# A change to a kernel

A Trainium2 kernel in raw Bass. Each change is traced through the code before it is run; then its result is given, and at the end why.

## The inputs

From the reference program:

~~~python
kernel_name = 'mk_seq_postln_d1_jaxref_r4_864b27'
_drawn_inputs = setup_inputs
def setup_inputs(seed: int=0):
    np.random.seed(seed)
    _w = jnp.asarray
    def _L0_attn_setup():
        import jax, jax.numpy as jnp
        import numpy as np
        B, L, DM = (4, 512, 256)
        key = jax.random.key(seed)
        ks = jax.random.split(key, 13)
        n = lambda k, shape, s=1.0: jax.random.normal(k, shape, dtype=jnp.float32) * s
        W_SCALE = 0.02
        K_SCALE = 0.02
        return {'u': n(ks[0], (B, L, DM)), 'Wq': n(ks[1], (DM, DM), W_SCALE), 'bq': n(ks[2], (DM,), W_SCALE), 'Wk': n(ks[3], (DM, DM), W_SCALE), 'bk': n(ks[4], (DM,), W_SCALE), 'Wv': n(ks[5], (DM, DM), W_SCALE), 'bv': n(ks[6], (DM,), W_SCALE), 'k_kernel': n(ks[7], (DM, L), K_SCALE), 'k_D': n(ks[8], (DM,)), 'ssm_kernel': n(ks[9], (DM, L), K_SCALE), 'D': n(ks[10], (DM,)), 'Wo': n(ks[11], (DM, DM), W_SCALE), 'bo': n(ks[12], (DM,), W_SCALE)}
    _L0_attn_in = _L0_attn_setup()
    def _L0_ffn_setup():
        import jax, jax.numpy as jnp
        import numpy as np
        import math
        BETA = 0.9
        THRESHOLD = 1.0
        NUM_STEPS = 5
        ALPHA = 2.0
        @jax.custom_vjp
        def spike_fn(u):
            return (u > 0).astype(u.dtype)
        def _spike_fwd(u):
            return (spike_fn(u), u)
        def _spike_bwd(u, g):
            s = jnp.pi / 2.0 * ALPHA * u
            return (g * (ALPHA / 2.0) / (1.0 + s * s),)
        spike_fn.defvjp(_spike_fwd, _spike_bwd)
        key = jax.random.key(seed)
        k1, k2, k3 = jax.random.split(key, 3)
        n_embd = 256
        x = jax.random.normal(k1, (4, 512, n_embd), dtype=jnp.float32)
        W_fc = jax.random.normal(k2, (4 * n_embd, n_embd), dtype=jnp.float32) / math.sqrt(n_embd)
        W_proj = jax.random.normal(k3, (n_embd, 4 * n_embd), dtype=jnp.float32) / math.sqrt(4 * n_embd)
        return {'x': x, 'W_fc': W_fc, 'W_proj': W_proj}
    _L0_ffn_in = _L0_ffn_setup()
    _d = {'L0_attn_u': _L0_attn_in['u'], 'L0_attn_Wq': _L0_attn_in['Wq'], 'L0_attn_bq': _L0_attn_in['bq'], 'L0_attn_Wk': _L0_attn_in['Wk'], 'L0_attn_bk': _L0_attn_in['bk'], 'L0_attn_Wv': _L0_attn_in['Wv'], 'L0_attn_bv': _L0_attn_in['bv'], 'L0_attn_k_kernel': _L0_attn_in['k_kernel'], 'L0_attn_k_D': _L0_attn_in['k_D'], 'L0_attn_ssm_kernel': _L0_attn_in['ssm_kernel'], 'L0_attn_D': _L0_attn_in['D'], 'L0_attn_Wo': _L0_attn_in['Wo'], 'L0_attn_bo': _L0_attn_in['bo'], 'L0_ffn_W_fc': _L0_ffn_in['W_fc'], 'L0_ffn_W_proj': _L0_ffn_in['W_proj']}
    _x0 = _d['L0_attn_u']
    _d['L0_attn_u'] = jax.random.normal(jax.random.fold_in(jax.random.key(seed), 1), (16, 512, 256), dtype=_x0.dtype)
    del _x0
    return _d
def setup_inputs(seed=0):
    import zlib
    import numpy as np
    out = dict(_drawn_inputs(seed))
    spreads = {}
    factors = {'L0_attn_bq': 8.0,
     'L0_attn_bk': 8.0,
     'L0_attn_bv': 8.0,
     'L0_attn_k_kernel': 5.25,
     'L0_attn_k_D': 2.704,
     'L0_attn_ssm_kernel': 5.227}
    for name, (base, spread) in spreads.items():
        noise = np.random.default_rng([zlib.crc32(name.encode()), seed]).standard_normal(out[name].shape)
        drawn = base * np.exp(spread * noise) if base else spread * noise
        out[name] = jnp.asarray(drawn.astype(out[name].dtype))
    for name, factor in factors.items():
        out[name] = (out[name] * factor).astype(out[name].dtype)
    return out
~~~

## The kernel

This version passes the check below. Parts that the changes do not touch are left out, as marked.

~~~python
from contextlib import ExitStack
import concourse.bass as bass
from concourse import mybir
ALU = mybir.AluOpType
ACT = mybir.ActivationFunctionType
F32 = mybir.dt.float32
F16 = mybir.dt.float16
BF16 = mybir.dt.bfloat16
I32 = mybir.dt.int32
AX = mybir.AxisListType
P = 128
B, L, D, F = 16, 512, 256, 1024
NI = L // P
DT = D // P
FT = F // P
TOK = B * L
COL = NI * B
CH = 32
NC = D // CH
G = 8
GPC = CH // G
NG = D // G
HG = G // 2
HP = P // 2
ROWS = P + D * 2 * L
NU = 8
UP = TOK // NU
EPS = 1e-5
X1S = 2.0 ** 10
cW, cK1, cK2, cF, cP, cH, cLK, cLV, cBK, cBV, cL1 = range(11)
NST = 11
# ... lines 32 to 34 left out
    def spikes(bits):
        y = np.array(bits, np.int32).view(np.float32)
        mem, n = np.float32(0.0), 0
        for _ in range(5):
            reset = one if mem > one else np.float32(0.0)
            mem = np.float32(np.float32(np.float32(beta * mem) + y) - reset)
            n += bool(mem > one)
        return n
# ... lines 43 to 53 left out
def build(nc, uT, u, wcat, wk_n, wv_n, bias, bo, k1, k2, kd1, kd2, woT, wf_n, wfT, wpT, out):
    theta = spike_thresholds()
    STAIRS = 2 * len(theta)
    w16_dram = nc.dram_tensor("w16_dram", [P, NC, 2, DT * 3 * CH], F16, kind="Internal").ap()
    kpad_dram = nc.dram_tensor("kpad_dram", [2, 2, ROWS], F16, kind="Internal").ap()
    with ExitStack() as ctx:
        def sb(name, shape, dt):
            return ctx.enter_context(nc.sbuf_tensor(name, shape, dt))
        def sem(name):
            return ctx.enter_context(nc.semaphore(name))
# ... lines 64 to 81 left out
        KB = 256
        arena = sb("arena", [P, 628 * KB // 4], F32)
        at = [0]
        def part(kb, shape, dt, pattern=None, **dims):
            a = arena[:, int(at[0]):int(at[0] + kb * KB)]
            at[0] += kb * KB
            if dt != F32:
                a = a.bitcast(dt)
            return a.rearrange(pattern, **dims) if pattern else a
# ... lines 91 to 97 left out
        causal = part(0.25, None, F16)
        zeros = part(0.25, None, F16)
        bias_b = part(3, None, F32, "p (c s d) -> p c s d", c=NC, s=3)
        T = part(6 * 8, None, F16, "p (k c a n) -> p k c a n", k=6, c=HG, a=2)
# ... lines 102 to 137 left out
        ps = ctx.enter_context(nc.psum_tensor("ps", [P, 8, 512], F32))
        PA = ps[:, 0:4, :]
        PC1 = ps[:, 4:6, :]
        PC2 = ps[:, 6:8, :]
        PT = ps[:, 0:2, :]
        PW = ps[:, 2:4, :]
        PH = ps[:, 4:6, :]
        PD = ps[:, 6:8, :]
# ... lines 146 to 154 left out
        u_hi, u_lo = sem("u_hi"), sem("u_lo")
        t_in = [sem(f"t_in{n}") for n in range(6)]
        t_zero = sem("t_zero")
        c1_masked, c2_masked = sem("c1_masked"), sem("c2_masked")
        c1_copied, c2_copied = sem("c1_copied"), sem("c2_copied")
        c1_half, c2_half = sem("c1_half"), sem("c2_half")
        w16_out = sem("w16_out")
# ... lines 162 to 182 left out
        GC = G * COL
        HC = HG * COL
        ust = qy[:, :].rearrange("p (t n) -> p t n", t=DT)
        def quarter_of(a, quarter):
            return a.rearrange("p (d i b) -> p b i d", d=CH, i=NI)[:, 4 * quarter:4 * quarter + 4]
        def dense(a):
            return a.rearrange("p (b i d) -> p b i d", b=4, i=NI)
        def group_of(s):
            return (s % GPC) * GC
        def shifted(slot):
            t = T[:, slot].rearrange("p c a n -> p (c a) n")
            return t[HP:P, :, HP:L], t[0:HP, :, 0:L - HP]
        PAIR = 2 * GPC
        def phase1(eng, step):
            with eng.Fori(0, NC // 2 - 1) as pair:
                for s in range(PAIR):
                    step(s, pair * PAIR, True)
            last = (NC // 2 - 1) * PAIR
            for s in range(PAIR):
                step(s, last, s < GPC)
        @block.sync
        def _(sp):
# ... lines 205 to 212 left out
            sp.wait_ge(kpad_out, 96)
            def load_windows(conv, half, g):
                row = HG * 2 * L
                first = kpad_dram[conv, 0, P + (2 * g + half) * row:]
                slot = 4 + half if conv else g % 2 * 2 + half
                sp.dma_start(T[0:HP, slot].rearrange("p c a n -> p (c a n)"),
                             bass.AP(first.tensor, first.offset, [[ROWS - HP // 2, 2], [-1, HP // 2], [1, row]])
                             ).then_inc(t_in[slot], 16)
            def load_w(chunk, r):
                sp.dma_start(wcur[:, r].rearrange("p a t x -> p (a t x)"),
                             w16_dram[:, bass.ds(chunk, 1)].rearrange("p c a x -> p (c a x)")
                             ).then_inc(ld_wcur[r], 16)
            for conv, g in ((0, 0), (0, 1), (1, 0)):
                for half in range(2):
                    load_windows(conv, half, g)
            sp.wait_ge(w16_out, 16)
            load_w(0, 0)
            load_w(1, 1)
            for s in range(NG):
                chunk = s // GPC + 2
                if s % GPC == 0 and chunk < NC:
                    sp.wait_ge(proj, GPC * (chunk - 1))
                    load_w(chunk, chunk % 2)
                if s + 2 < NG:
                    for half in range(2):
                        sp.wait_ge(c1_half, 2 * s + half + 1)
                        load_windows(0, half, s + 2)
                if s:
                    for half in range(2):
                        sp.wait_ge(c2_half, 2 * s + half - 1)
                        load_windows(1, half, s)
                if s == NG - GPC:
                    sp.wait_ge(proj, GPC * NC)
                    sp.dma_start(wf_nat, wf_n.rearrange("(t p) n -> p t n", p=P)).then_inc(ld_f, 16)
                if s == NG - GPC + 1:
                    sp.dma_start(wf_st, wfT.rearrange("(t p) n -> p t n", p=P)).then_inc(ld_f, 16)
                if s == NG - GPC + 2:
                    sp.dma_start(wp_st, wpT.rearrange("(t p) n -> p t n", p=P)).then_inc(ld_f, 16)
            sp.dma_start(wo, woT.rearrange("(t p) n -> p t n", p=P)).then_inc(ld_wo, 16)
            sp.dma_start(bo_b[:, 0:D], bo.partition_broadcast(P)).then_inc(ld_wo, 16)
            def load_u(b, r):
                sp.dma_start(ub[:, r], u[bass.ds(b * NI, NI)].rearrange("i p n -> p i n")).then_inc(ld_t[r], 16)
            def store(b, r):
                sp.wait_ge(ob_ready, b + 1)
                sp.dma_start(out[bass.ds(b * NI, NI)].rearrange("i p n -> p i n"), ob[:, r]).then_inc(stored[r], 16)
            load_u(0, 0)
            load_u(1, 1)
            with sp.Fori(0, B // 2 - 1) as pair:
                for r in range(2):
                    b = pair * 2 + r
                    sp.wait_ge(r_ready, b + 1)
                    load_u(b + 2, r)
                    store(b, r)
            store(B - 2, 0)
            store(B - 1, 1)
            for r in range(2):
                sp.wait_ge(stored[r], 16 * (B // 2))
        @block.scalar
        def _(act):
            for c, d in enumerate((kd1, kd2)):
                act.dma_start(kd_st[:, c], d.rearrange("(t p) -> p t", p=P),
                              allow_slow_non_contiguous=True).then_inc(ld_k, 16)
            act.dma_start(bias_b.rearrange("p c s d -> p (c s d)"), bias.partition_broadcast(P)).then_inc(ld_b, 16)
            act.wait_ge(scales1, 1)
            for c in range(2):
                nc.scalar.activation(ksplit[:, c, :, 0], k_st[:, c], ACT.Copy,
                                     scale=s1[:, cK1 + c:cK1 + c + 1]).then_inc(kpad_hi, 1)
            nc.scalar.activation(w16[:, :, 0], w_st, ACT.Copy, scale=s1[:, cW:cW + 1]).then_inc(w_hi, 1)
            act.wait_ge(kpad_lo, 2)
            act.wait_ge(kpad_hi, 2)
            act.wait_ge(kpad_zero, 1)
            for copy in range(2):
                for c in range(2):
                    act.dma_start(kpad_dram[c, copy, P:].rearrange("(t p n) -> p t n", p=P, t=DT),
                                  ksplit[:, c].rearrange("p t a n -> p t (a n)")).then_inc(kpad_out, 16)
                act.dma_start(kpad_dram[:, copy, 0:P], zeros[0:2, :]).then_inc(kpad_out, 16)
            act.wait_ge(w_lo, 1)
            act.wait_ge(w_hi, 1)
            act.dma_start(w16_dram, w16).then_inc(w16_out, 16)
            act.wait_ge(scales2, 1)
            act.wait_ge(w16_out, 16)
            for n in range(NU):
                nc.scalar.activation(u16[:, 0, :, n * UP:(n + 1) * UP], ust[:, :, n * UP:(n + 1) * UP], ACT.Copy,
                                     scale=s2[:, 0:1]).then_inc(u_hi, 1)
            def k_part(quarter, r, n):
                act.wait_ge(ktmp_ready, n + 1)
                nc.scalar.activation(quarter_of(k16[:, r, 0], quarter), dense(ktmp[:, quarter % 2]), ACT.Copy
                                     ).then_inc(k_hi, 1)
            def copy_windows(g):
                for half in range(2):
                    act.wait_ge(c2_masked, 2 * g + half + 1)
                    nc.scalar.activation(*shifted(4 + half), ACT.Copy).then_inc(c2_copied, 1)
            def step(s, base, more, first=False):
                act.wait_ge(kv_ready, base + s + 1)
                nc.scalar.activation(kv16[:, s % 2, 0], vbuf[:, s // GPC, group_of(s):group_of(s) + GC], ACT.Copy
                                     ).then_inc(kv_hi, 1)
                if not first:
                    copy_windows(base + s - 1)
                if more:
                    k_part(s % GPC, (s // GPC + 1) % 2, base + s + GPC)
            act.wait_ge(kpad_out, 96)
            act.wait_ge(w_lo, 1)
            for quarter in range(GPC):
                k_part(quarter, 0, quarter)
            for s in range(PAIR):
                step(s, 0, True, s == 0)
            with act.Fori(1, NC // 2 - 1) as pair:
                for s in range(PAIR):
                    step(s, pair * PAIR, True)
            for s in range(PAIR):
                step(s, NG - PAIR, s < GPC)
            act.wait_ge(ld_f, 48)
            for t in range(FT):
                nc.scalar.activation(junk[:, t * D:(t + 1) * D], wf_nat[:, t], ACT.Square,
                                     accum_out=tmp1[:, 8 + t:9 + t]).then_inc(squares, 1)
            copy_windows(NG - 1)
            act.wait_ge(scales3, 1)
            nc.scalar.activation(wf16[:, 0], wf_st, ACT.Copy, scale=s1[:, cF:cF + 1]).then_inc(f_hi, 1)
            nc.scalar.activation(wp16[:, 0], wp_st, ACT.Copy, scale=s1[:, cP:cP + 1]).then_inc(f_hi, 1)
            def y_turn(i):
                act.wait_ge(y_turned, i + 1)
                nc.scalar.activation(yT, PT, ACT.Copy).then_inc(yT_ready, 1)
            def norm(half, i, r):
                src, dst = (rb, x1[:, r]) if half == 0 else (x2, ob[:, r])
                act.wait_ge((nm_ready, nm2_ready)[half], i + 1)
                for j in range(NI):
                    last = nc.scalar.activation(dst[:, j], src[:, j], ACT.Identity, bias=nm[:, half, j:j + 1],
                                                scale=rs[:, half, j:j + 1])
                last.then_inc((x1_ready, ob_ready)[half], 1)
            def x_turn(i, r):
                act.wait_ge(x_turned, i + 1)
                nc.scalar.activation(x16[:, r, 0], PT, ACT.Copy, scale=X1S).then_inc(x_hi, 1)
            def hidden_relu(i, f):
                act.wait_ge(up_done, i * FT + f + 1)
                if not isinstance(i, int) or i >= 1:
                    act.wait_ge(hh_ready, i * FT + f - FT + 1)
                nc.scalar.activation(rl[:, f], PH[:, f % 2], ACT.Relu, scale=al[:, 4:5]).then_inc(rl_ready, 1)
            def hidden_hi(i, f):
                act.wait_ge(hh_ready, i * FT + f + 1)
                nc.scalar.activation(h16[:, 0, f], hh[:, f % 4], ACT.Copy).then_inc(h_hi, 1)
            def body(i, r, first, last):
                if not last:
                    y_turn(i + 1)
                if not first:
                    act.wait_ge(down_done, i * 2)
                for f in range(FT + 4):
                    if f < FT:
                        hidden_relu(i, f)
                    if f >= 4:
                        hidden_hi(i, f - 4)
                if not first:
                    act_store_wait(i, r)
                    norm(1, i - 1, 1 - r)
                if not last:
                    norm(0, i + 1, 1 - r)
                    x_turn(i + 1, 1 - r)
            def act_store_wait(i, r):
                if isinstance(i, int):
                    if i >= 3:
                        act.wait_ge(stored[1 - r], 16 * ((i - 1) // 2))
                elif r == 0:
                    act.wait_ge(stored[1], (i // 2 if False else stored_turn[0]) * 16)
                else:
                    act.wait_ge(stored[0], stored_turn[1] * 16)
            stored_turn = [0, 0]
            y_turn(0)
            norm(0, 0, 0)
            x_turn(0, 0)
            body(0, 0, True, False)
            body(1, 1, False, False)
            body(2, 0, False, False)
            with act.Fori(1, B // 2 - 1) as pair:
                stored_turn[1] = pair
                body(pair * 2 + 1, 1, False, False)
                stored_turn[0] = pair
                body(pair * 2 + 2, 0, False, False)
            body(B - 1, 1, False, True)
            act.wait_ge(stored[1], 16 * (B // 2 - 1))
            norm(1, B - 1, 1)
        @block.gpsimd
        def _(pool):
            nc.gpsimd.memset(ident[:, :], 0.0).then_inc(id_zero, 1)
            nc.gpsimd.memset(zeros, 0.0).then_inc(kpad_zero, 1)
            nc.gpsimd.memset(causal, 1.0).then_inc(id_zero, 1)
            nc.gpsimd.memset(half_neg[:, :], -0.5).then_inc(id_zero, 1)
            nc.gpsimd.memset(eps[:, :], EPS).then_inc(id_zero, 1)
            pool.wait_ge(id_zero, 4)
            nc.gpsimd.affine_select(out=ident[:, :], in_=ident[:, :], compare_op=ALU.not_equal, fill=1.0,
                                    base=0, pattern=[[-1, P]], channel_multiplier=1).then_inc(id_done, 1)
            nc.gpsimd.affine_select(out=causal, in_=causal, compare_op=ALU.is_ge, fill=0.0,
                                    base=0, pattern=[[1, P]], channel_multiplier=-1).then_inc(id_done, 1)
            pool.wait_ge(st_done, 1)
            nc.gpsimd.partition_all_reduce(gm[:, 0:NST], st[:, 0:NST], P, bass.bass_isa.ReduceOp.max
# ... lines 406 to 409 left out
            def k_part(quarter, r, n):
                pool.wait_ge(k_hi, n + 1)
                nc.gpsimd.tensor_tensor(quarter_of(k16[:, r, 1], quarter), dense(ktmp[:, quarter % 2]),
                                        quarter_of(k16[:, r, 0], quarter), ALU.subtract).then_inc(k_lo, 1)
            def step(s, base, more):
                pool.wait_ge(kv_hi, base + s + 1)
                nc.gpsimd.tensor_tensor(kv16[:, s % 2, 1], vbuf[:, s // GPC, group_of(s):group_of(s) + GC],
                                        kv16[:, s % 2, 0], ALU.subtract).then_inc(kv_lo, 1)
                if more:
                    k_part(s % GPC, (s // GPC + 1) % 2, base + s + GPC)
            for quarter in range(GPC):
                k_part(quarter, 0, quarter)
            phase1(pool, step)
            pool.wait_ge(st2_done, 1)
            nc.gpsimd.partition_all_reduce(gm[:, cF:cF + 3], st[:, cF:cF + 3], P, bass.bass_isa.ReduceOp.max
                                           ).then_inc(gm2_done, 1)
            ysrc = qy[:, :].rearrange("p (d i b) -> p i d b", d=D, i=NI)
            def gather(i, r):
                if not isinstance(i, int):
                    pool.wait_ge(y_turned, i - 1)
                nc.gpsimd.tensor_copy(yst[:, r], ysrc[:, :, :, bass.ds(i, 1)].rearrange("p i d b -> p i (d b)")
                                      ).then_inc(yst_ready, 1)
            def add_bo(i, r, nth):
                pool.wait_ge(ld_t[r], 16 * nth)
                nc.gpsimd.tensor_tensor(ub[:, r], ub[:, r],
                                        bo_b[:, 0:D].unsqueeze(1).to_broadcast([P, NI, D]), ALU.add
                                        ).then_inc(ub_ready, 1)
            def h_part(i, f):
                pool.wait_ge(h_hi, i * FT + f + 1)
                nc.gpsimd.tensor_tensor(h16[:, 1, f], hh[:, f % 4], h16[:, 0, f], ALU.subtract).then_inc(h_lo, 1)
            def root(half, i):
                pool.wait_ge((r_ready, x2_ready)[half], i + 1)
                nc.gpsimd.tensor_tensor(ve[:, half], mv[:, half, :, 1], eps[:, :], ALU.add
                                        ).then_inc(ve_ready[half], 1)
                pool.wait_ge(ve_ready[half], i + 1)
                nc.gpsimd.tensor_tensor(rs[:, half], ve[:, half], half_neg[:, :], ALU.pow
                                        ).then_inc((rs_ready, rs2_ready)[half], 1)
            pool.wait_ge(ld_wo, 32)
            add_bo(0, 0, 1)
            pool.wait_ge(y_ready, NG)
            gather(0, 0)
            gather(1, 1)
            root(0, 0)
            add_bo(1, 1, 1)
            def body(i, r, nth, left):
                for f in range(FT):
                    h_part(i, f)
                if left:
                    root(0, i + 1)
                if left > 1:
                    gather(i + 2, r)
                    add_bo(i + 2, r, nth)
                root(1, i)
            with pool.Fori(0, B // 2 - 1) as pair:
                body(pair * 2, 0, pair + 2, 2)
                body(pair * 2 + 1, 1, pair + 2, 2)
            body(B - 2, 0, 0, 1)
            body(B - 1, 1, 0, 0)
        @block.tensor
        def _(pe):
            def project(quarter, r, n, pieces=None):
                if pieces is not None:
                    pe.wait_ge(u_lo, pieces)
                if not isinstance(n, int) or n >= 1:
                    pe.wait_ge(proj_read, n)
                for b in range(4 * quarter, 4 * quarter + 4):
# ... lines 476 to 485 left out
                last.then_inc(proj, 1)
            def convolve(conv, out, data, s, nth, done):
                for half in range(2):
                    pe.wait_ge((c1_copied, c2_copied)[conv], 2 * nth + half - 1)
                    for c in range(HG):
                        ch = half * HG + c
                        k = 0
                        for delta in range(NI):
# ... lines 494 to 505 left out
            def conv1(s, g, k_ready):
                pe.wait_ge(k_lo, k_ready)
                if not isinstance(g, int) or g >= 2:
                    pe.wait_ge(kv_ready, g - 1)
                convolve(0, PC1[:, s % 2], lambda a, ch: k16[:, s // GPC, a,
                                                             group_of(s) + ch * COL:group_of(s) + (ch + 1) * COL],
                         s, g + 1, c1_half)
            def conv2(s, g):
                pe.wait_ge(kv_lo, g + 1)
                if not isinstance(g, int) or g >= 2:
                    pe.wait_ge(y_ready, g - 1)
                convolve(1, PC2[:, s % 2], lambda a, ch: kv16[:, s % 2, a, ch * COL:(ch + 1) * COL],
                         s, g + 1, c2_half)
            def step(s, base, more, first=False):
                g = base + s
                conv1(s, g, base + (s // GPC + 1) * GPC)
                if more:
                    if s % GPC == 0:
                        pe.wait_ge(ld_wcur[(s // GPC + 1) % 2], (chunk_reg[0] + s // GPC + 1) * 16)
                    project(s % GPC, (s // GPC + 1) % 2, g + GPC)
                if not first:
                    conv2((s - 1) % PAIR, g - 1)
# ... lines 528 to 538 left out
            def turn(src, done):
                for i in range(NI):
                    for t in range(DT):
                        last = nc.tensor.transpose(PT[:, t, i * P:(i + 1) * P], src[:, i, t * P:(t + 1) * P],
                                                   ident[:, :])
                last.then_inc(done, 1)
            def turn_y(i, r):
                pe.wait_ge(yst_ready, i + 1)
                if not isinstance(i, int) or i >= 1:
                    pe.wait_ge(x_lo, i)
                    pe.wait_ge(x_hi, i)
                turn(yst[:, r], y_turned)
            def project_out(i):
                pe.wait_ge(yT_ready, i + 1)
                if not isinstance(i, int) or i >= 1:
                    pe.wait_ge(r_ready, i)
                for j in range(NI):
                    for t in range(DT):
                        last = nc.tensor.matmul(PW[:, j // 2, (j % 2) * D:(j % 2 + 1) * D], yT[:, t, j * P:(j + 1) * P],
                                                wo[:, t], start=(t == 0), stop=(t == DT - 1))
                last.then_inc(wo_done, 1)
            def turn_x(i, r):
                pe.wait_ge(x1_ready, i + 1)
                turn(x1[:, r], x_turned)
            def up(i, r):
                pe.wait_ge(x_hi, i + 1)
                pe.wait_ge(x_lo, i + 1)
                for f in range(FT):
                    if not (isinstance(i, int) and i == 0 and f < 2):
                        pe.wait_ge(rl_ready, i * FT + f - 1)
                    k = 0
# ... lines 570 to 574 left out
                    last.then_inc(up_done, 1)
            def down_part(i, j, f, h, w, first, last):
                return nc.tensor.matmul(PD[:, j // 2, (j % 2) * D:(j % 2 + 1) * D],
                                        h16[:, h, f, j * P:(j + 1) * P], wp16[:, w, f], start=first, stop=last)
            def down_first(i):
                if not isinstance(i, int) or i >= 1:
                    pe.wait_ge(stair, i * STAIRS)
                for f in range(FT):
                    pe.wait_ge(h_hi, i * FT + f + 1)
                    for j in (0, 2):
                        for w in range(2):
                            down_part(i, j, f, 0, w, f == 0 and w == 0, False)
                for f in range(FT):
                    pe.wait_ge(h_lo, i * FT + f + 1)
                    for j in (0, 2):
                        down_part(i, j, f, 1, 0, False, f == FT - 1)
            def down(i, j):
                for f in range(FT):
                    for h, w in ((0, 0), (0, 1), (1, 0)):
                        last = down_part(i, j, f, h, w, f == 0 and (h, w) == (0, 0), f == FT - 1 and h == 1)
                last.then_inc(down_done, 1)
            def body(i, r, last):
                if not last:
                    turn_y(i + 1, 1 - r)
                up(i, r)
                if not last:
                    project_out(i + 1)
                down_first(i)
                down(i, 1)
                if not last:
                    turn_x(i + 1, 1 - r)
                down(i, 3)
# ... lines 607 to 612 left out
            pe.wait_ge(f_hi, 2)
            body(0, 0, False)
            with pe.Fori(0, B // 2 - 1) as pair:
                body(pair * 2 + 1, 1, False)
                body(pair * 2 + 2, 0, False)
            body(B - 1, 1, True)
        @block.vector
        def _(dve):
            links = [0]
            def link(ins):
                links[0] += 1
                ins.then_inc(vlink, 1)
                dve.wait_ge(vlink, links[0])
            def pow2(dst, inv, src, tmp):
                link(nc.vector.tensor_scalar(tmp, src, 1e-12, None, ALU.max))
                link(nc.vector.tensor_scalar(tmp.bitcast(I32), tmp.bitcast(I32), 0x7F800000, None, ALU.bitwise_and))
                link(nc.vector.tensor_scalar(dst.bitcast(I32), tmp.bitcast(I32), -1.0, float(268 << 23),
                                             ALU.mult, ALU.add))
                link(nc.vector.tensor_scalar(inv.bitcast(I32), dst.bitcast(I32), -1.0, float(254 << 23),
                                             ALU.mult, ALU.add))
            nc.vector.memset(T[HP:P].rearrange("p k c a n -> p (k c a) n")[:, :, 0:HP], 0.0).then_inc(t_zero, 1)
            link(nc.vector.memset(st[:, :], 0.0))
            dve.wait_ge(ld_k, 64)
# ... lines 636 to 638 left out
            def max_abs(dst, src, axis=AX.XY):
                link(nc.vector.tensor_reduce(dst, src, axis, ALU.max, apply_absolute_value=True))
            def max_of_row_sums(col, src, n):
                link(nc.vector.tensor_reduce(tmp1[:, 0:n], src, AX.X, ALU.add, apply_absolute_value=True))
                max_abs(st[:, col:col + 1], tmp1[:, 0:n], AX.X)
            for c in range(2):
# ... lines 645 to 658 left out
            for c in range(2):
                dve.wait_ge(kpad_hi, c + 1)
                nc.vector.scalar_tensor_tensor(ksplit[:, c, :, 1], k_st[:, c], s1[:, cK1 + c:cK1 + c + 1],
                                               ksplit[:, c, :, 0], ALU.mult, ALU.subtract).then_inc(kpad_lo, 1)
            for n in range(NU):
                dve.wait_ge(ld_u[n], 16)
                max_abs(um[:, n:n + 1], ust[:, :, n * UP:(n + 1) * UP])
                if n == 0:
                    dve.wait_ge(w_hi, 1)
                    nc.vector.scalar_tensor_tensor(w16[:, :, 1], w_st, s1[:, cW:cW + 1], w16[:, :, 0],
                                                   ALU.mult, ALU.subtract).then_inc(w_lo, 1)
            nc.vector.tensor_reduce(um[:, NU:NU + 1], um[:, 0:NU], AX.X, ALU.max).then_inc(um_done, 1)
            dve.wait_ge(gu_done, 1)
            link(nc.vector.tensor_copy(m2[:, 0:1], gu[:, :]))
            link(nc.vector.tensor_scalar(tmp1[:, 0:1], gu[:, :], gm[:, cLV:cLV + 1], gm[:, cBV:cBV + 1],
                                         ALU.mult, ALU.add))
            link(nc.vector.tensor_scalar(m2[:, 1:2], gu[:, :], gm[:, cLK:cLK + 1], gm[:, cBK:cBK + 1],
                                         ALU.mult, ALU.add))
            link(nc.vector.tensor_scalar(m2[:, 2:3], m2[:, 1:2], gm[:, cL1:cL1 + 1], tmp1[:, 0:1],
                                         ALU.mult, ALU.mult))
            pow2(s2[:, :], i2[:, :], m2[:, 0:3], tmp1[:, 0:3])
            uw = al[:, 1:2]
            link(nc.vector.tensor_tensor(uw, i2[:, 0:1], i1[:, cW:cW + 1], ALU.mult))
            nc.vector.tensor_tensor(al[:, 0:1], uw, s2[:, 1:2], ALU.mult)
            link(nc.vector.tensor_scalar(tmp1[:, 0:1], s2[:, 2:3], i2[:, 1:2], i1[:, cK1:cK1 + 1], ALU.mult, ALU.mult))
            link(nc.vector.tensor_tensor(al[:, 2:3], tmp1[:, 0:1], uw, ALU.mult))
            nc.vector.tensor_scalar(al[:, 3:4], i2[:, 2:3], i1[:, cK2:cK2 + 1], uw, ALU.mult, ALU.mult)
            nc.vector.tensor_scalar(bias_b[:, :, 1:3], bias_b[:, :, 1:3], s2[:, 0:1], s1[:, cW:cW + 1],
                                    ALU.mult, ALU.mult)
            nc.vector.tensor_scalar(bias_b[:, :, 0], bias_b[:, :, 0], s2[:, 1:2], None, ALU.mult
                                    ).then_inc(scales2, 1)
            dve.wait_ge(scales2, 1)
            def split_u(n):
                dve.wait_ge(u_hi, n + 1)
                cols = slice(n * UP, (n + 1) * UP)
                nc.vector.scalar_tensor_tensor(u16[:, 1, :, cols], ust[:, :, cols], s2[:, 0:1], u16[:, 0, :, cols],
                                               ALU.mult, ALU.subtract).then_inc(u_lo, 1)
            def read_projection(quarter, r, n, chunk):
                dve.wait_ge(proj, n + 1)
                if not isinstance(n, int) or n >= 2:
                    dve.wait_ge(k_lo, n - 1)
                tiles = PA.rearrange("p b (i x) -> p (b i) x", i=NI)
                kt = ktmp[:, quarter % 2].rearrange("p (m d) -> p m d", d=CH)
                for s, dst in ((0, kt), (1, quarter_of(vbuf[:, r], quarter)),
                               (2, quarter_of(qy[:, bass.ds(chunk * CH * COL, CH * COL)], quarter))):
                    bb = bias_b[:, bass.ds(chunk, 1), s].to_broadcast([P, 4 * NI, CH])
                    src = tiles[:, :, s * CH:(s + 1) * CH]
                    if s == 0:
                        nc.vector.scalar_tensor_tensor(dst, src, al[:, 0:1], bb, ALU.mult, ALU.add
                                                       ).then_inc(ktmp_ready, 1)
                    else:
                        last = nc.vector.tensor_tensor(dst, src.rearrange("p (b i) d -> p b i d", i=NI),
                                                       bb.rearrange("p (b i) d -> p b i d", i=NI), ALU.add)
                last.then_inc(proj_read, 1)
            dve.wait_ge(id_done, 2)
            dve.wait_ge(t_zero, 1)
            for quarter in range(GPC):
                for n in range(quarter * NU // GPC, (quarter + 1) * NU // GPC):
                    split_u(n)
                if quarter == 0:
                    dve.wait_ge(u_lo, 2)
                if quarter:
                    read_projection(quarter - 1, 0, quarter - 1, 0)
            read_projection(GPC - 1, 0, GPC - 1, 0)
            def times_v(s, g, n):
                dve.wait_ge(c1_half, 2 * g + 2)
                dve.wait_ge(proj_read, n)
                v = vbuf[:, s // GPC, group_of(s):group_of(s) + GC]
                nc.vector.scalar_tensor_tensor(v, PC1[:, s % 2], al[:, 2:3], v, ALU.mult, ALU.mult
                                               ).then_inc(kv_ready, 1)
            def times_q(s, g):
                dve.wait_ge(c2_half, 2 * g + 2)
                q = qy[:, bass.ds(g * GC, GC)]
                nc.vector.scalar_tensor_tensor(q, PC2[:, s % 2], al[:, 3:4], q, ALU.mult, ALU.mult
                                               ).then_inc(y_ready, 1)
            def mask(conv, s, g, half):
                slot = 4 + half if conv else s % 2 * 2 + half
                dve.wait_ge(t_in[slot], 16 * (g + 1) if conv else 8 * (g - s % 2) + 16)
                tri = T[0:HP, slot].rearrange("p c a n -> p (c a) n")[:, :, 0:HP]
                nc.vector.tensor_tensor(tri, tri, causal[0:HP, 0:HP].unsqueeze(1).to_broadcast([HP, 2 * HG, HP]),
                                        ALU.mult).then_inc((c1_masked, c2_masked)[conv], 1)
            def windows1(s, g):
                for half in range(2):
                    mask(0, s, g, half)
                for half in range(2):
                    dve.wait_ge(c1_masked, 2 * g + half + 1)
                    nc.vector.tensor_copy(*shifted(s % 2 * 2 + half)).then_inc(c1_copied, 1)
            def windows2(s, g):
                for half in range(2):
                    mask(1, s, g, half)
            def step(s, base, more, chunk, first=False):
                g = base + s
                if not (first and s < 2):
                    times_q((s - 2) % PAIR, g - 2)
                if not (isinstance(base, int) and g == NG - 1):
                    windows1((s + 1) % PAIR, g + 1)
                times_v(s, g, base + (s // GPC + 1) * GPC)
                if not (first and s == 0):
                    windows2(s, g - 1)
                if more:
                    if s % GPC == 0 and not (first and s == 0):
                        dve.wait_ge(kv_lo, g)
                    read_projection(s % GPC, (s // GPC + 1) % 2, g + GPC, chunk + s // GPC + 1)
            windows1(0, 0)
            for s in range(PAIR):
                step(s, 0, True, 0, True)
            with dve.Fori(1, NC // 2 - 1) as pair:
                for s in range(PAIR):
                    step(s, pair * PAIR, True, pair * 2)
            for s in range(PAIR):
                step(s, NG - PAIR, s < GPC, NC - 2)
            dve.wait_ge(ld_f, 48)
            max_abs(st[:, cF:cF + 1], wf_st)
            max_abs(st[:, cP:cP + 1], wp_st)
            dve.wait_ge(squares, FT)
            max_abs(tmp1[:, 0:1], tmp1[:, 8:16], AX.X)
            nc.vector.tensor_scalar(st[:, cH:cH + 1], tmp1[:, 0:1], float(D) * 1.001, None, ALU.mult
                                    ).then_inc(st2_done, 1)
            windows2(0, NG - 1)
            times_q(PAIR - 2, NG - 2)
            dve.wait_ge(gm2_done, 1)
            pow2(s1[:, 3:6], i1[:, 3:6], gm[:, 3:6], tmp1[:, 0:3])
            b32 = srh[:, :].bitcast(I32)
            link(nc.vector.tensor_scalar(b32, s1[:, cH:cH + 1].bitcast(I32), 1, None, ALU.logical_shift_right))
            link(nc.vector.tensor_scalar(b32, b32, float(127 << 22), None, ALU.add))
            link(nc.vector.tensor_scalar(b32, b32, 0x7F800000, None, ALU.bitwise_and))
            link(nc.vector.tensor_scalar(al[:, 4:5], srh[:, :], i1[:, cF:cF + 1], 1.0 / X1S, ALU.mult, ALU.mult))
            link(nc.vector.tensor_scalar(tmp1[:, 0:1], srh[:, :], srh[:, :], s1[:, cP:cP + 1], ALU.mult, ALU.mult))
            for n, edge in enumerate(theta):
                last = nc.vector.tensor_scalar(th[:, n:n + 1], tmp1[:, 0:1], edge, None, ALU.mult)
            last.then_inc(scales3, 1)
            dve.wait_ge(f_hi, 1)
            nc.vector.scalar_tensor_tensor(wf16[:, 1], wf_st, s1[:, cF:cF + 1], wf16[:, 0],
                                           ALU.mult, ALU.subtract).then_inc(f_lo, 1)
            dve.wait_ge(f_hi, 2)
            nc.vector.scalar_tensor_tensor(wp16[:, 1], wp_st, s1[:, cP:cP + 1], wp16[:, 0],
                                           ALU.mult, ALU.subtract).then_inc(f_lo, 1)
            times_q(PAIR - 1, NG - 1)
            def norm_factors(half, i, src):
                dve.wait_ge((sum_ready, sum2_ready)[half], i + 1)
                for j in range(NI):
                    last = nc.vector.bn_stats(bst[:, half, j], src[:, j])
                last.then_inc(moments[half], 1)
                dve.wait_ge(moments[half], i + 1)
                nc.vector.memset(cell[:, half:half + 1], 0.0)
                for j in range(NI):
                    last = nc.vector.bn_aggr(mv[:, half, j], bst[:, half, j])
                last.then_inc((r_ready, x2_ready)[half], 1)
            def norm_shift(half, i):
                dve.wait_ge((rs_ready, rs2_ready)[half], i + 1)
                nc.vector.scalar_tensor_tensor(nm[:, half], mv[:, half, :, 0], -1.0, rs[:, half], ALU.mult, ALU.mult
                                               ).then_inc((nm_ready, nm2_ready)[half], 1)
            def first_sum(i, r):
                dve.wait_ge(wo_done, i + 1)
                dve.wait_ge(ub_ready, i + 1)
                if not isinstance(i, int) or i >= 1:
                    dve.wait_ge(x1_ready, i)
                nc.vector.tensor_tensor(rb.rearrange("p i n -> p (i n)"), PW.rearrange("p a n -> p (a n)"),
                                        ub[:, r].rearrange("p i n -> p (i n)"), ALU.add).then_inc(sum_ready, 1)
                norm_factors(0, i, rb)
                norm_shift(0, i)
            def split_x(i, r):
                dve.wait_ge(x_hi, i + 1)
                nc.vector.scalar_tensor_tensor(x16[:, r, 1], PT, X1S, x16[:, r, 0], ALU.mult, ALU.subtract
                                               ).then_inc(x_lo, 1)
            def square(i, f):
                dve.wait_ge(rl_ready, i * FT + f + 1)
                if not (isinstance(i, int) and i == 0 and f < 4):
                    dve.wait_ge(h_lo, i * FT + f - 3)
                nc.vector.tensor_tensor(hh[:, f % 4], rl[:, f], rl[:, f], ALU.mult).then_inc(hh_ready, 1)
            def spikes(i, half):
                dve.wait_ge(down_done, i * 2 + half + 1)
                y, c = PD[:, half], cnt[:, half * 512:(half + 1) * 512]
                for n in range(len(theta)):
                    if n == 0:
                        ins = nc.vector.tensor_scalar(c, y, th[:, 0:1], None, ALU.is_gt)
                    else:
                        dve.wait_ge(stair, i * STAIRS + half * len(theta) + n)
                        ins = nc.vector.scalar_tensor_tensor(c, y, th[:, n:n + 1], c, ALU.is_gt, ALU.add)
                    ins.then_inc(stair, 1)
            def second_sum(i, r, first):
                dve.wait_ge(stair, i * STAIRS + STAIRS)
                if not first:
                    dve.wait_ge(ob_ready, i)
                nc.vector.scalar_tensor_tensor(x2.rearrange("p i n -> p (i n)"), cnt, 1.0 / len(theta),
                                               x1[:, r].rearrange("p i n -> p (i n)"), ALU.mult, ALU.add
                                               ).then_inc(sum2_ready, 1)
                norm_factors(1, i, x2)
            first_sum(0, 0)
            split_x(0, 0)
            def body(i, r, first, last):
                for f in range(FT):
                    square(i, f)
                    if f == 0 and not first:
                        norm_shift(1, i - 1)
                if not last:
                    first_sum(i + 1, 1 - r)
                spikes(i, 0)
                if not last:
                    split_x(i + 1, 1 - r)
                spikes(i, 1)
                second_sum(i, r, first)
            body(0, 0, True, False)
            with dve.Fori(0, B // 2 - 1) as pair:
                body(pair * 2 + 1, 1, False, False)
                body(pair * 2 + 2, 0, False, False)
            body(B - 1, 1, False, True)
            norm_shift(1, B - 1)
def kernel(**inputs):
    import numpy as np
    import concourse.bacc as bacc
    from concourse.bass_utils import run_bass_kernel_spmd
    f = {k[3:]: np.asarray(v) for k, v in inputs.items()}
    u = np.ascontiguousarray(f["attn_u"]).reshape(B * NI, P, D)
    wk, wv, wq = f["attn_Wk"], f["attn_Wv"], f["attn_Wq"]
    wcat = np.stack([w.T.reshape(D, NC, CH) for w in (wk, wv, wq)], axis=2)
    wcat = wcat.reshape(DT, P, NC, 3 * CH).transpose(1, 2, 0, 3).reshape(P, NC, DT * 3 * CH)
    bias = np.stack([f[n].reshape(NC, CH) for n in ("attn_bk", "attn_bv", "attn_bq")], axis=1).reshape(3 * D)
    arrays = {
        "uT": u.reshape(TOK, D).T, "u": u, "wcat": wcat, "wk_n": wk, "wv_n": wv, "bias": bias, "bo": f["attn_bo"],
        "k1": f["attn_k_kernel"], "k2": f["attn_ssm_kernel"], "kd1": f["attn_k_D"], "kd2": f["attn_D"],
        "woT": f["attn_Wo"].T, "wf_n": f["ffn_W_fc"], "wfT": f["ffn_W_fc"].T, "wpT": f["ffn_W_proj"].T,
    }
    nc = bacc.Bacc("TRN2", target_bir_lowering=False, num_devices=1, dynamic_dma_scratch_size=1024)
    ins, args = {}, []
    for name, a in arrays.items():
        ins[f"in_{name}"] = np.ascontiguousarray(a)
        args.append(nc.dram_tensor(f"in_{name}", a.shape, mybir.dt.from_np(a.dtype), kind="ExternalInput").ap())
    args.append(nc.dram_tensor("out", (B * NI, P, D), F32, kind="ExternalOutput").ap())
# ... lines 888 to 891 left out
~~~

## The check

Each version is built for the chip and then run in the instruction-level simulator with its race detector on. The run must end, and the outputs must be finite and agree with the reference within bounds. A version can fail by a data race, a semaphore race, a deadlock, NaN or inf, wrong values, a read of memory that it has not written, or a refusal by the build. The simulator fills memory that was never written with NaN and refuses most reads of bytes that still belong to an earlier tile.

## Change 1, to the kernel above

~~~diff
--- before.py
+++ after.py
@@ -298,25 +298,27 @@
                 act.wait_ge(ktmp_ready, n + 1)
                 nc.scalar.activation(quarter_of(k16[:, r, 0], quarter), dense(ktmp[:, quarter % 2]), ACT.Copy
                                      ).then_inc(k_hi, 1)
-            def copy_windows(g):
-                for half in range(2):
-                    act.wait_ge(c2_masked, 2 * g + half + 1)
-                    nc.scalar.activation(*shifted(4 + half), ACT.Copy).then_inc(c2_copied, 1)
-            def step(s, base, more, first=False):
+            def copy_windows(s, g, half):
+                act.wait_ge(c1_masked, 2 * g + half + 1)
+                nc.scalar.activation(*shifted(s % 2 * 2 + half), ACT.Copy).then_inc(c1_copied, 1)
+            def step(s, base, more):
+                windows = not (isinstance(base, int) and base + s == NG - 1)
+                if windows:
+                    copy_windows(s + 1, base + s + 1, 0)
                 act.wait_ge(kv_ready, base + s + 1)
                 nc.scalar.activation(kv16[:, s % 2, 0], vbuf[:, s // GPC, group_of(s):group_of(s) + GC], ACT.Copy
                                      ).then_inc(kv_hi, 1)
-                if not first:
-                    copy_windows(base + s - 1)
+                if windows:
+                    copy_windows(s + 1, base + s + 1, 1)
                 if more:
                     k_part(s % GPC, (s // GPC + 1) % 2, base + s + GPC)
             act.wait_ge(kpad_out, 96)
             act.wait_ge(w_lo, 1)
+            copy_windows(0, 0, 0)
+            copy_windows(0, 0, 1)
             for quarter in range(GPC):
                 k_part(quarter, 0, quarter)
-            for s in range(PAIR):
-                step(s, 0, True, s == 0)
-            with act.Fori(1, NC // 2 - 1) as pair:
+            with act.Fori(0, NC // 2 - 2) as pair:
                 for s in range(PAIR):
                     step(s, pair * PAIR, True)
             for s in range(PAIR):
@@ -325,7 +327,6 @@
             for t in range(FT):
                 nc.scalar.activation(junk[:, t * D:(t + 1) * D], wf_nat[:, t], ACT.Square,
                                      accum_out=tmp1[:, 8 + t:9 + t]).then_inc(squares, 1)
-            copy_windows(NG - 1)
             act.wait_ge(scales3, 1)
             nc.scalar.activation(wf16[:, 0], wf_st, ACT.Copy, scale=s1[:, cF:cF + 1]).then_inc(f_hi, 1)
             nc.scalar.activation(wp16[:, 0], wp_st, ACT.Copy, scale=s1[:, cP:cP + 1]).then_inc(f_hi, 1)
@@ -710,8 +711,24 @@
                         last = nc.vector.tensor_tensor(dst, src.rearrange("p (b i) d -> p b i d", i=NI),
                                                        bb.rearrange("p (b i) d -> p b i d", i=NI), ALU.add)
                 last.then_inc(proj_read, 1)
+            def mask(conv, s, g, half):
+                slot = 4 + half if conv else s % 2 * 2 + half
+                dve.wait_ge(t_in[slot], 16 * (g + 1) if conv else 8 * (g - s % 2) + 16)
+                tri = T[0:HP, slot].rearrange("p c a n -> p (c a) n")[:, :, 0:HP]
+                nc.vector.tensor_tensor(tri, tri, causal[0:HP, 0:HP].unsqueeze(1).to_broadcast([HP, 2 * HG, HP]),
+                                        ALU.mult).then_inc((c1_masked, c2_masked)[conv], 1)
+            def windows1(s, g):
+                for half in range(2):
+                    mask(0, s, g, half)
+            def windows2(s, g):
+                for half in range(2):
+                    mask(1, s, g, half)
+                for half in range(2):
+                    dve.wait_ge(c2_masked, 2 * g + half + 1)
+                    nc.vector.tensor_copy(*shifted(4 + half)).then_inc(c2_copied, 1)
             dve.wait_ge(id_done, 2)
             dve.wait_ge(t_zero, 1)
+            windows1(0, 0)
             for quarter in range(GPC):
                 for n in range(quarter * NU // GPC, (quarter + 1) * NU // GPC):
                     split_u(n)
@@ -731,21 +748,6 @@
                 q = qy[:, bass.ds(g * GC, GC)]
                 nc.vector.scalar_tensor_tensor(q, PC2[:, s % 2], al[:, 3:4], q, ALU.mult, ALU.mult
                                                ).then_inc(y_ready, 1)
-            def mask(conv, s, g, half):
-                slot = 4 + half if conv else s % 2 * 2 + half
-                dve.wait_ge(t_in[slot], 16 * (g + 1) if conv else 8 * (g - s % 2) + 16)
-                tri = T[0:HP, slot].rearrange("p c a n -> p (c a) n")[:, :, 0:HP]
-                nc.vector.tensor_tensor(tri, tri, causal[0:HP, 0:HP].unsqueeze(1).to_broadcast([HP, 2 * HG, HP]),
-                                        ALU.mult).then_inc((c1_masked, c2_masked)[conv], 1)
-            def windows1(s, g):
-                for half in range(2):
-                    mask(0, s, g, half)
-                for half in range(2):
-                    dve.wait_ge(c1_masked, 2 * g + half + 1)
-                    nc.vector.tensor_copy(*shifted(s % 2 * 2 + half)).then_inc(c1_copied, 1)
-            def windows2(s, g):
-                for half in range(2):
-                    mask(1, s, g, half)
             def step(s, base, more, chunk, first=False):
                 g = base + s
                 if not (first and s < 2):
@@ -759,7 +761,6 @@
                     if s % GPC == 0 and not (first and s == 0):
                         dve.wait_ge(kv_lo, g)
                     read_projection(s % GPC, (s // GPC + 1) % 2, g + GPC, chunk + s // GPC + 1)
-            windows1(0, 0)
             for s in range(PAIR):
                 step(s, 0, True, 0, True)
             with dve.Fori(1, NC // 2 - 1) as pair:
~~~

### Trace

1. The diff, hunk by hunk.
 - ACT `copy_windows` now takes `(s, g, half)`, waits on `c1_masked`, copies within T slots 0-3 and increments `c1_copied`. It previously used slots 4-5 with the c2 semaphores.
 - ACT `step` copies window g+1 half 0 before `kv_hi` and half 1 after it. It skips both at g = NG-1.
 - ACT prologue: two `copy_windows(0, 0, ...)` calls are added. The peeled first pair is removed, and the loop bounds go from `Fori(1, NC // 2 - 1)` to `Fori(0, NC // 2 - 2)`.
 - ACT tail: `copy_windows(NG - 1)` is removed.
 - DVE: `mask`, `windows1` and `windows2` move up. `windows1` only masks. `windows2` masks, then copies slots 4-5 and increments `c2_copied`.
 - DVE: `windows1(0, 0)` moves ahead of `split_u`.

2. Constants: NC = 256/32 = 8, GPC = 4, PAIR = 8, NG = 32. There are therefore four pairs, with bases 0, 8, 16 and 24.

3. Slots and directions. ACT calls `copy_windows(s + 1, base + s + 1, half)` with slot `s % 2 * 2 + half`. For s = 7, s+1 = 8 gives slots 0 and 1. DVE uses `(s + 1) % PAIR` = 0, which gives the same slots. `shifted` returns the destination `T[HP:P, :, HP:L]` first and the source `T[0:HP, :, 0:L - HP]` second, matching both calls. Both operands are F16 in SBUF, which ACT and DVE may both read and write. This closes.

4. Could ACT copy before the mask or the load has landed? For g = 0, DVE waits `t_in[0]` >= 8*0+16 = 16, the full DMA count, then masks and increments `c1_masked` to 1. ACT waits for 1, and for 2 on half 1. The mask instruction itself carries the increment, so the order is a completion order. `t_zero` is waited on DVE before `windows1(0, 0)`, so PE inherits the zeroed columns through `c1_masked` and `c1_copied`. This closes.

5. Could the copy overwrite a slot PE still reads? Window g+1 uses the slots of window g-1. SP issues its load after `c1_half` >= 2(g-1)+half+1, DVE masks after `t_in`, and ACT follows `c1_masked`. In the other direction, SP reloads only after `c1_half`, and PE waited `c1_copied` >= 2(g+1)+half-1 before that convolution. The order holds both ways.

6. `windows2` on DVE: the copy for half h waits `c2_masked` >= 2g+h+1, an explicit same-engine wait. The Trainium skill's Vector engine page says the pipeline drain alone does not make a read-after-write safe, so this wait is needed, and it is present. PE waits `c2_copied` >= 2g+h+1, which matches.

7. Do the waits removed from ACT uncover anything? ACT rewrites `kv16[:, s % 2, 0]` after `kv_ready` >= g+1. DVE runs `times_q(g-2)` before `times_v(g)`, and `times_q` waited `c2_half` >= 2(g-2)+2, so conv2(g-2) has finished. `k_part` overwrites the old chunk's k16 after `times_v(g)` waited `c1_half` >= 2g+2. Both close without the removed `c2_masked` wait. At the tail, `scales3` comes after `windows2(0, NG - 1)` in DVE program order. The arena layout is left out, so aliasing of `junk` with other buffers cannot be checked fully.

8. Startup cycle? `windows1(0, 0)` needs the SP loads, which need `kpad_out` 96. ACT issues those DMAs before waiting for `scales2`, and `u_hi` also comes before ACT's first `copy_windows`. No printed line forms a cycle here.

9. Does the new ACT loop cover all four pairs? First, the meaning of the bound. `phase1` runs `Fori(0, NC // 2 - 1)` = `Fori(0, 3)` and then a separate pair at `last = (NC // 2 - 1) * PAIR` = 24. For 32 groups the loop must run pairs 0, 1, 2, so the end is exclusive. SP's `Fori(0, B // 2 - 1)` followed by `store(B - 2, 0)` agrees. The old ACT code was peeled pair 0, `Fori(1, 3)` = pairs 1 and 2, then base 24: all four.
 The new ACT code is `Fori(0, NC // 2 - 2)` = `Fori(0, 2)`, pairs 0 and 1, and then the final unrolled pair at base NG - PAIR = 24. Base 16, groups 16 to 23, is never issued on ACT. DVE, PE and Pool still run it.

10. Follow ACT to that point. Its last looped step is g = 15. It has copied windows 0 through 16, so `c1_copied` = 34. `kv_hi` = 16, and the last `k_part` is n = 19, so `k_hi` = 20. The next ACT instruction comes from `step(0, 24, True)`: `copy_windows(1, 25, 0)` waits `c1_masked` >= 2*25+0+1 = 51.

11. Can DVE reach 51?
 - Step 15: DVE masks window 16, `c1_masked` = 34.
 - Step 16: it masks window 17, reaching 36. `times_v(16)` needs conv1(16), which needs `c1_copied` up to 34 and `k_lo` >= 16+4 = 20. Both are available. `read_projection` with n = 20 waits `k_lo` >= 19, also met, and `kv_lo` >= 16 is met.
 - Step 17: `times_q(15)` needs conv2(15), with `kv_lo` >= 16 and `c2_copied` from DVE step 16, so it can finish. `windows1` masks window 18, reaching 38. `times_v(17)` waits `c1_half` >= 36.
 - PE conv1(17) half 0 waits `c1_copied` >= 2*18+0-1 = 35. The value is 34, and only ACT increments it.

12. The cycle: ACT waits for `c1_masked` 51 (value 38), DVE waits for `c1_half` 36, and PE waits for `c1_copied` 35 behind ACT. Pool at step 16 waits `kv_hi` >= 17 with value 16. SP stalls on `c1_half` for group 17. No other engine increments these semaphores.

13. Could another fault appear first? Up to group 16 every ACT step carries the right index and the accesses are ordered as in steps 4 to 7. The output stores come only after phase 1, so no wrong value reaches `out`. The mismatched pair blocks at its first wait, before any out-of-order copy happens. The hang does not depend on the schedule. The redistribution of copies between engines is sound; the loop bound is the fault. The forecast is a deadlock in the third pair.

Verdict before the run: it deadlocks (chance of passing: 2 in 100).

### Result

The version deadlocked.

~~~text
DeadlockException: Deadlock detected!
simulate(): machine quiescent with 53 timeline(s) still parked — deadlock:
  core 0 I-1092: parked on SemWait { wait: SyncWait { sync_type: semaphore, id: 154, ant_name: Some("kv_hi"), wait_mode: sem_ge_reg, wait_value: None, wait_reg: Some("Pool_tmp_1089") }, receive_overhead_ns: 35 }
  core 0 I-218: parked on SemWait { wait: SyncWait { sync_type: semaphore, id: 143, ant_name: Some("c1_half"), wait_mode: sem_ge_imm, wait_value: Some(35), wait_reg: None }, receive_overhead_ns: 0 }
  core 0 I-4350: parked on SemWait { wait: SyncWait { sync_type: semaphore, id: 141, ant_name: Some("c1_copied"), wait_mode: sem_ge_reg, wait_value: None, wait_reg: Some("PE_tmp_4347") }, receive_overhead_ns: 29 }
~~~

## Trying a fix

Step 9 found the fault, the bound in `act.Fori(0, NC // 2 - 2)`. The message fits steps 11 and 12: Pool is parked on `kv_hi`, PE on `c1_copied`, and SP on `c1_half` at 35 = 2*17+0+1. ACT must also issue base 16.

~~~diff
--- before.py
+++ after.py
@@ -319,5 +319,5 @@
             for quarter in range(GPC):
                 k_part(quarter, 0, quarter)
-            with act.Fori(0, NC // 2 - 2) as pair:
+            with act.Fori(0, NC // 2 - 1) as pair:
                 for s in range(PAIR):
                     step(s, pair * PAIR, True)
~~~

`Fori(0, 3)` issues bases 0, 8 and 16, and the unrolled pair issues 24, so ACT covers all 32 groups and `c1_copied` reaches 64. Window g+1 needs only masks that DVE issues before `times_v(g)`, so no new cycle appears. The remaining risk is a fault hidden behind the hang: the earlier window copies or ACT's changed tail meeting an arena alias in left-out lines. The printed waits order the visible accesses, so a pass is likely. Chance of passing: 92 in 100.

The patched version passed the check.

The run confirms that base 16 was the missing pair, and that the moved window copies and early masks run with no race reported. It cures the fault, keeps the redistribution and adds no wait. The patched version was not run on a chip. The left-out arena layout stays unread, and the printed code shows no other loop to mend.

## Why change 1 failed

The deciding rule comes from the code: every increment that a wait needs must be issued. Here each trip of ACT covers one pair, so its looped and unrolled trips must add up to the four pairs of the engines that wait on it. Before the change, ACT's peeled first pair, its loop from 1 and the unrolled last pair made four. A chip would hang too, because no engine can supply the missing increments; this was not run there.

The trace in hindsight. Step 9 decided it by counting ACT's pairs against the 32 groups, and steps 10 to 12 followed the counts to the cycle; they hold. Step 7 left the aliasing of `junk` open, as the arena layout is left out. The patched version's pass shows that the moved copies and early masks ran with no race reported in the simulator; it does not prove the aliasing safe on a chip.

To carry over. When the bounds or the peeled iterations of a loop change on one engine of a semaphore-linked kernel, count the increments which that engine issues, looped plus unrolled, against the counts that other engines wait for.
